# A change to a kernel

A Trainium2 kernel in raw Bass. Each change is traced through the code before it is run; then its result is given, and at the end why.

## The inputs

The reference program's inputs, by name, type and shape:

~~~text
x: float32 [128, 128, 128]
adj: float32 [128, 128, 128]
L0_gnn_Wq: float32 [128, 128]
L0_gnn_bq: float32 [128]
L0_gnn_Wk: float32 [128, 128]
L0_gnn_bk: float32 [128]
L0_gnn_Wv: float32 [128, 128]
L0_gnn_bv: float32 [128]
L0_gnn_Wo: float32 [128, 128]
L0_gnn_bo: float32 [128]
L0_ffn_Wr: float32 [128, 8]
L0_ffn_W1s: float32 [128, 512]
L0_ffn_b1s: float32 [512]
L0_ffn_W2s: float32 [512, 128]
L0_ffn_b2s: float32 [128]
L0_ffn_W1p: float32 [8, 128, 512]
L0_ffn_b1p: float32 [8, 512]
L0_ffn_W2p: float32 [8, 512, 128]
L0_ffn_b2p: float32 [8, 128]
~~~

## The kernel

This version passes the check below. Parts that the changes do not touch are left out, as marked.

~~~python
from contextlib import ExitStack
import concourse.bass as bass
from concourse import mybir
ALU = mybir.AluOpType
ACT = mybir.ActivationFunctionType
AX_X = mybir.AxisListType.X
F32 = mybir.dt.float32
U32 = mybir.dt.uint32
I32 = mybir.dt.int32
F16 = mybir.dt.float16
BF16 = mybir.dt.bfloat16
P = 128
NT = 128
GT = 4
NG = NT // GT
H = 8
HD = 16
VW = 2 * HD
HH = H // 2
NEG = -9000000000000000.0
EPS = 1e-5
# ... lines 22 to 27 left out
UT = GT * P
# ... lines 29 to 31 left out
ROW = P + 2
# ... lines 33 to 39 left out
XS = 64.0
WS = 64.0
HS = 16.0
def attention_phase(nc, ctx, d, x_res, x_rows, row_words, logits, rt, row_sent, xT_dram, slots_dram):
    def sb(name, shape, dt=F32):
        return ctx.enter_context(nc.sbuf_tensor(name, shape, dt))
    def ps(name, shape, dt=F32):
        return ctx.enter_context(nc.psum_tensor(name, shape, dt))
# ... lines 48 to 60 stand in the diff
    key = sb("key", [P, GT])
    pick = rt.pick
# ... lines 63 to 75 stand in the diff
    probs = sb("probs", [P, 2, H, P])
    pT = sb("pT", [P, 2, H, P])
# ... lines 78 to 85 stand in the diff
    rs1 = sb("rs1", [P, 2, GT])
    bn2 = sb("bn2", [P, GT, 6])
    mv2 = sb("mv2", [P, GT, 2])
    ve1 = sb("ve1", [P, GT])
    ve2 = sb("ve2", [P, GT])
# ... lines 91 to 95 left out
    S = ps("S", [P, 4, 512])
    PT = ps("PT", [P, HH, P])
    OD = ps("OD", [P, 512])
    ON = ps("ON", [P, 512])
    M0 = ps("M0", [P, 512])
    S_heads = S[:, :, 0:2 * P].rearrange("p r (e k) -> p r e k", e=2)
    RANK = ON[:, H * VW:H * VW + GT * E].rearrange("p (j e) -> p j e", e=E)
    ON_heads = ON[:, 0:H * VW].rearrange("p (h c) -> p h c", h=H)
# ... lines 104 to 113 stand in the diff
    s = {n: sem(n) for n in names}
    def wait(eng, name, count):
        if not (isinstance(count, int) and count <= 0):
# ... lines 117 to 131 stand in the diff
        return LAST.get((g, task), M0) if isinstance(g, int) else M0
    def m0_free(pe, task, g):
        at = [t[0] for t in M0_ORDER].index(task)
        while True:
            at -= 1
            if at < 0:
                at, g = len(M0_ORDER) - 1, g - 1
                if isinstance(g, int) and g < -1:
                    return
            _, off, emptied = M0_ORDER[at]
            if has(g, off):
                wait(pe, emptied, g - off + 1)
                return
    ids_set = sem("ids_set")
    scan_steps = sem("scan_steps")
    xT_stored = [sem("xT_stored0"), sem("xT_stored1")]
    last_turned = {NG - 2: sem("last_turned0"), NG - 1: sem("last_turned1")}
    def rows_turned(eng, g):
        if isinstance(g, int) and g in last_turned:
            eng.wait_ge(last_turned[g], GT * 16)
        else:
            wait(eng, "x2T_in", (g + 1) * GT * 16)
    NCONST = 13
    distance = probs[:, :, :, :].rearrange("p b h k -> p (b h k)").bitcast(I32)[:, 0:SCALE_COLS]
    phase = pT[:, :, :, :].rearrange("p b h k -> p (b h k)").bitcast(I32)[:, 0:SCALE_COLS]
# ... lines 157 to 235 stand in the diff
        step(-1, 1)
        step(0, 0)
        step(1, 1)
        step(2, 0)
        step(3, 1)
        with eng.Fori(2, NG // 2 - 1) as r:
            step(2 * r, 0)
            step(2 * r + 1, 1)
        step(NG - 2, 0)
        step(NG - 1, 1)
# ... lines 246 to 277 stand in the diff
            pool.tensor_scalar(ve2[:], mv2[:, :, 1], EPS, 1.0 / (XS * XS), ALU.add, ALU.mult).then_inc(s["ve2_done"], 1)
            wait(pool, "ve2_done", g + 1)
            pool.tensor_tensor(rs2s[:], ve2[:], half[:], ALU.pow).then_inc(s["rs2_done"], 1)
            pool.tensor_tensor(xc2[:], x_res[:, bass.ds(g * GT, GT), :], mv2[:, :, 0:1].to_broadcast([P, GT, P]),
                               ALU.subtract).then_inc(s["xc2_done"], 1)
            wait(pool, "rs2_done", g + 1)
            wait(pool, "xc2_done", g + 1)
# ... lines 285 to 300 stand in the diff
            pool.tensor_tensor(rows[:, :, 1], xc2[:], rows[:, :, 0], ALU.subtract).then_inc(s["split_done"], 1)
        def mask(g, q):
            pool.wait_ge(adj_loaded[q], (g // 2 + 1) * 16)
            wait(pool, "s_ps", (g - 1) * GT)
            pool.tensor_scalar(negmask[:, q], adj[:, q], 0.0, NEG, ALU.is_le, ALU.mult).then_inc(s["mask_ready"], 1)
        def scatter(g, j, paced=None):
# ... lines 307 to 320 stand in the diff
            late = has(g, 5) and g < NG
            if late:
                scatter(g - 5, 0, g * GT)
            if has(g, -1):
                mask(g + 1, (g + 1) % 2)
            if late:
                scatter(g - 5, 1, g * GT + 1)
            if has(g, -2):
# ... lines 329 to 334 stand in the diff
                scatter(g - 5, 3)
        for g in range(NG - 5, SENT):
            for j in range(GT):
                scatter(g, j)
# ... lines 339 to 351 stand in the diff
        dve.tensor_scalar(phase, distance, E - 1, None, ALU.bitwise_and).then_inc(scan_steps, 1)
        dve.wait_ge(scan_steps, 1)
        dve.tensor_scalar(rt.later[:], phase, 0.0, None, ALU.is_equal).then_inc(scan_steps, 1)
# ... lines 355 to 367 stand in the diff
            wait(dve, "xn_ready", g - 1)
            wait(dve, "aggr1", g)
            for j in range(GT):
                last = dve.bn_stats(bn1[:, j, :], x_res[:, g * GT + j, :])
            last.then_inc(s["bn1_done"], 1)
        def gather1(g, q):
            wait(dve, "bn1_done", g + 1)
            if not isinstance(g, int):
                dve.memset(turn[:], 0.0)
# ... lines 377 to 388 stand in the diff
            set_up(dve, g)
            wait(dve, "x2_done", g + 1)
            wait(dve, "aggr2", g)
            for j in range(GT):
                last = dve.bn_stats(bn2[:, j, :], x_res[:, g * GT + j, :])
            last.then_inc(s["bn2_done"], 1)
        def gather2(g):
            set_up(dve, g)
            wait(dve, "bn2_done", g + 1)
            wait(dve, "xs2_done", g)
            for j in range(GT):
                last = dve.bn_aggr(mv2[:, j, :], bn2[:, j, :])
            last.then_inc(s["aggr2"], 1)
        def normalise(t, g, q, j):
            wait(dve, "on_ps", t + 1)
            wait(dve, "norm_done", t)
            dve.reciprocal(rden[:], ON_heads[:, :, HD]).then_inc(s["rec_done"], 1)
            wait(dve, "rec_done", t + 1)
            if j == 0:
                wait(dve, "aT_ps", g - 1)
            dve.tensor_tensor(attn[:, q, j], ON_heads[:, :, 0:HD], rden[:].unsqueeze(2).to_broadcast([P, H, HD]),
                              ALU.mult).then_inc(s["norm_done"], 1)
        def softmax_shift(t, b):
            wait(dve, "s_ps", t + 1)
# ... lines 413 to 416 left out
            dve.tensor_tensor(probs[:, b].rearrange("p (r e) k -> p r e k", e=2), S_heads,
                              smax[:].rearrange("p (r e) -> p r e", e=2).unsqueeze(3).to_broadcast([P, 4, 2, P]),
                              ALU.subtract).then_inc(s["sub_done"], 1)
        def choose(g, q):
            set_up(dve, g)
            lg = logits[:, bass.ds(g * GT, GT), :]
            top = rt.top1[:, bass.ds(g * GT, GT)]
            keys = rt.keys[:].unsqueeze(1).to_broadcast([P, GT, E])
            wait(dve, "lg_sb", g + 1)
            dve.tensor_reduce(top, lg, AX_X, ALU.max).then_inc(s["top_done"], 1)
            set_up(dve, g)
            wait(dve, "top_done", g + 1)
            dve.tensor_tensor(eq[:], lg, top.unsqueeze(2).to_broadcast([P, GT, E]), ALU.is_equal).then_inc(s["eq_done"], 1)
            wait(dve, "eq_done", g + 1)
            dve.tensor_tensor(eq[:], eq[:], keys, ALU.mult).then_inc(s["keyed"], 1)
# ... lines 432 to 434 left out
            dve.tensor_tensor(pick[:, q, 0:GT], key[:].unsqueeze(2).to_broadcast([P, GT, E]), keys,
                              ALU.is_equal).then_inc(s["pick_done"], 1)
            set_up(dve, g)
            wait(dve, "pick_done", g + 1)
            dve.scalar_tensor_tensor(out=lg, in0=pick[:, q, 0:GT], scalar=-3.0e38, in1=lg,
                                     op0=ALU.mult, op1=ALU.add).then_inc(s["rest_done"], 1)
        def place(g, q, turned):
            wait(dve, "rank_ps", g + 1)
            wait(dve, "on_ps", turned)
            dve.tensor_tensor(eq[:], RANK, pick[:, q, 0:GT], ALU.mult).then_inc(s["slot_terms"], 1)
            with nc.allow_low_precision(reason="whole numbers up to 2048"):
                dve.tensor_reduce(count[:, 1 - q], pick[:, q].rearrange("p j e -> p e j"), AX_X, ALU.add).then_inc(s["counted"], 1)
            set_up(dve, g)
            wait(dve, "slot_terms", g + 1)
            with nc.allow_low_precision(reason="whole numbers below 2 ** 24"):
                dve.tensor_reduce(rt.pair_slot[:, bass.ds(g * GT, GT), 0], eq[:], AX_X, ALU.add).then_inc(s["slot_ready"], 1)
        def step(g, q):
            if isinstance(g, int) and g == -1:
                stats1(0, 0)
# ... lines 454 to 460 stand in the diff
                if has(t, 0, NT):
                    softmax_shift(t, j % 2)
                if j == 1 and has(g, 2):
                    residual(g - 2)
                if j == 3 and has(g, 4):
# ... lines 466 to 473 stand in the diff
                if j == 1 and has(g, 4):
                    choose(g - 4, q)
                if j == 0 and has(g, -2):
                    stats1(g + 2, q)
# ... lines 478 to 492 left out
                choose(g, g % 2)
                place(g, g % 2, NT)
        pair_blocks(dve, step)
        drain()
# ... lines 497 to 518 stand in the diff
            elif task == "lg":
                set_up(act, g)
                wait(act, "lg_ps", g + 1)
                act.activation(logits[:, bass.ds(g * GT, GT), :], M0[:, 0:GT * E].rearrange("p (j e) -> p j e", e=E),
                               ACT.Copy, scale=1.0 / (XS * WS)).then_inc(s["lg_sb"], 1)
        def keep_transposed(t, half):
            wait(act, "pt_ps", 2 * t + half + 1)
            if half == 0:
                wait(act, "pv_ps", t - 1)
            return PT[:, :, :]
# ... lines 529 to 536 stand in the diff
                    act.activation(pT[:, (j - 1) % 2, 0:HH], keep_transposed(t - 1, 0), ACT.Copy).then_inc(s["pt_sb"], 1)
                if a and has(a[1]):
                    evac(*a)
                if has(t, 1, NT):
                    act.activation(pT[:, (j - 1) % 2, HH:H], keep_transposed(t - 1, 1), ACT.Copy).then_inc(s["pt_sb"], 1)
                if has(t, 0, NT):
                    wait(act, "sub_done", t + 1)
                    pr = probs[:, j % 2]
                    act.activation(pr, pr, ACT.Exp).then_inc(s["exp_done"], 1)
# ... lines 546 to 551 stand in the diff
            evac("aT", NG - 2, 0)
            act.activation(pT[:, 1, HH:H], keep_transposed(NT - 1, 1), ACT.Copy).then_inc(s["pt_sb"], 1)
            for t in (NT - 2, NT - 1):
                wait(act, "pv_ps", t + 1)
                act.activation(oT[:], OD[:, 0:2 * P].rearrange("p (a t) -> p a t", a=2), ACT.Copy).then_inc(s["o_sb"], 1)
            evac("aT", NG - 1, 1)
            for g in range(NG - 3, NG):
                evac("lg", g, g % 2)
        pair_blocks(act, step)
        drain()
# ... lines 562 to 585 stand in the diff
                bank = last_bank(g, task)
                if bank is not M0:
                    wait(pe, "sub_done", NT)
                else:
                    m0_free(pe, task, step_g)
                for j in range(GT):
                    mm = pe.transpose(bank[:, j * P:(j + 1) * P], attn[:, q, j].rearrange("p h c -> p (h c)"), ident[:])
                mm.then_inc(s["aT_ps"], 1)
            elif task == "out":
                wait(pe, "aT_sb", g + 1)
# ... lines 596 to 603 stand in the diff
                if isinstance(g, int) and g >= NG - 3:
                    wait(pe, "lg_sb", g)
                else:
                    m0_free(pe, task, step_g)
                for j in range(GT):
                    for n, (a, b) in enumerate(((0, 0), (0, 1), (1, 0))):
                        mm = pe.matmul(M0[:, j * E:(j + 1) * E], xT[:, q, a, j * P:(j + 1) * P],
                                       wr16[:, b], start=n == 0, stop=n == 2)
                mm.then_inc(s["lg_ps"], 1)
        def rank(g, q, tiles):
# ... lines 614 to 616 left out
            pe.matmul(RANK, rt.before[:], pick[:, q, 0:GT], start=True, stop=False)
            pe.matmul(RANK, rt.ones[:], pick[:, q, GT].unsqueeze(1).to_broadcast([P, GT, E]), start=False, stop=False)
            for j in range(GT - 1):
                mm = pe.matmul(RANK[:, j + 1:GT], rt.ones[:], pick[:, q, j].unsqueeze(1).to_broadcast([P, GT - 1 - j, E]),
                               start=False, stop=j == GT - 2)
            mm.then_inc(s["rank_ps"], 1)
        def step(g, q):
# ... lines 624 to 635 stand in the diff
                        rows = slice(32 * r, 32 * r + 32)
                        pe.matmul(S_heads[:, r], QT[rows, q, j * P:(j + 1) * P], KT[rows, q, :, j * P:(j + 1) * P],
                                  start=True, stop=False)
                    for r in range(4):
                        mm = pe.matmul(S_heads[:, r], identb[:], negmask[:, q, j].unsqueeze(1).to_broadcast([P, 2, P]),
                                       start=False, stop=True)
                    mm.then_inc(s["s_ps"], 1)
                if j == 3 and has(g, 4):
                    rank(g - 4, q, min(t - 3, NT) if isinstance(t, int) else t - 3)
                if tasks[0] and has(tasks[0][1]):
                    m0_task(*tasks[0], g)
                if has(t, 1, NT):
                    wait(pe, "exp_done", t)
                    wait(pe, "pt_sb", 2 * (t - 1))
                    for h in range(HH):
                        mm = pe.transpose(PT[:, h], probs[:, (j - 1) % 2, h], ident[:])
                    mm.then_inc(s["pt_ps"], 1)
                if has(t, 3, NT):
                    wait(pe, "o_sb", t - 2)
                    wait(pe, "norm_done", t - 3)
# ... lines 656 to 662 stand in the diff
                    for h in range(HH):
                        mm = pe.transpose(PT[:, h], probs[:, (j - 1) % 2, HH + h], ident[:])
                    mm.then_inc(s["pt_ps"], 1)
                if has(t, 2, NT):
                    vq, vj = (q, j - 2) if j >= 2 else (1 - q, j + 2)
                    if vj == 0:
                        wait(pe, "v_sb", g + 1)
                    wait(pe, "pt_sb", 2 * (t - 1))
                    wait(pe, "o_sb", t - 2)
                    for a in range(2):
                        for r in range(HH):
                            mm = pe.matmul(OD[VW * r:VW * r + VW, a * P:(a + 1) * P], V[:, vq, vj, HH * a + r],
                                           pT[:, j % 2, HH * a + r], start=True, stop=True)
                    mm.then_inc(s["pv_ps"], 1)
                if tasks[2] and has(tasks[2][1]):
                    m0_task(*tasks[2], g)
        def turn_probs(half):
# ... lines 680 to 684 left out
            for h in range(HH):
                mm = pe.transpose(PT[:, h], probs[:, 1, half * HH + h], ident[:])
            mm.then_inc(s["pt_ps"], 1)
        def turn_output(t):
            wait(pe, "o_sb", t + 1)
            wait(pe, "norm_done", t)
            for a in range(2):
                mm = pe.transpose(ON[:, a * P:(a + 1) * P], oT[:, a], ident[:])
            mm.then_inc(s["on_ps"], 1)
        def times_V(t):
            wait(pe, "pt_sb", 2 * (t + 1))
            wait(pe, "o_sb", t)
            for a in range(2):
                for r in range(HH):
                    mm = pe.matmul(OD[VW * r:VW * r + VW, a * P:(a + 1) * P], V[:, 1, t % GT, HH * a + r],
                                   pT[:, t % 2, HH * a + r], start=True, stop=True)
            mm.then_inc(s["pv_ps"], 1)
        def drain():
            turn_probs(0)
            turn_output(NT - 3)
            m0_task("aT", NG - 2, 0, NG)
# ... lines 706 to 711 left out
            m0_task("aT", NG - 1, 1, NG)
            m0_task("out", NG - 1, 1, NG)
            for g in range(NG - 4, NG):
                rank(g, g % 2, NT)
                if g + 1 < NG:
                    m0_task("lg", g + 1, (g + 1) % 2, NG)
        pair_blocks(pe, step)
        drain()
def router_phase(nc, ctx, d, f, rt, logits, row_words, row_sent, xT_dram, slots_dram):
    def sb(name, shape, dt=F32):
        return ctx.enter_context(nc.sbuf_tensor(name, shape, dt))
    def sem(name):
        return ctx.enter_context(nc.semaphore(name))
    CH = 8
    CT = NT // CH
# ... lines 727 to 737 left out
    w_loaded = [sem("w_loaded0"), sem("w_loaded1")]
    w_scaled, w_hi, w_lo = sem("w_scaled"), sem("w_hi"), sem("w_lo")
    c_loaded, b2_loaded = sem("c_loaded"), sem("b2_loaded")
    biases_ps, biases_sb = sem("biases_ps"), sem("biases_sb")
    routed, diff_ready, exp2_ready = sem("routed"), sem("diff_ready"), sem("exp2_ready")
    pick2_ready, counts_ps, counts_sb, ranks_ps = sem("pick2_ready"), sem("counts_ps"), sem("counts_sb"), sem("ranks_ps")
    second_ids = sem("second_ids")
# ... lines 745 to 748 left out
    def _(sp):
# ... lines 750 to 752 left out
        sp.dma_start(f.ident[:], d["ident"]).then_inc(c_loaded, 16)
        sp.dma_start(bias_rows[0:E * FC], d["b1p"].rearrange("e (c p) -> (e c) p", p=P)).then_inc(c_loaded, 16)
        sp.dma_start(bias_rows[E * FC:EA * FC], d["b1s"].rearrange("(c p) -> c p", p=P)).then_inc(c_loaded, 16)
        sp.dma_start(f.b2s[:], d["b2s"].unsqueeze(0).to_broadcast([P, P])).then_inc(b2_loaded, 16)
        for u in range(2):
            sp.dma_start(f.xT[:, u].unsqueeze(1), xT_dram[u:u + 1].rearrange("o p a t -> p o a t"))\
                .then_inc(f.xT_ready[u], 16)
    @block.scalar
    def _(act):
        for n, parts in enumerate(shared_parts):
            st = f.hid[:, n]
            act.wait_ge(w_loaded[n], 16)
            act.activation(st, st, ACT.Copy, scale=WS).then_inc(w_scaled, 1)
            act.wait_ge(w_scaled, n + 1)
            act.activation(parts[0], st, ACT.Copy).then_inc(w_hi, 1)
        act.wait_ge(biases_ps, 1)
        act.activation(f.biases[:, :, :], f.B6[:, 0:NB].rearrange("p (e c) -> p e c", c=FC), ACT.Copy).then_inc(biases_sb, 1)
# ... lines 770 to 773 left out
    def _(pool):
        for g in range(SENT, KEPT):
            if g == KEPT - 1:
                for n, parts in enumerate(shared_parts):
                    pool.wait_ge(w_hi, n + 1)
                    pool.tensor_tensor(parts[1], f.hid[:, n], parts[0], ALU.subtract).then_inc(w_lo, 1)
            for j in range(GT):
                pool.wait_ge(row_sent[j], 16 * g)
                pool.indirect_dma_start(slots_dram, bass.IndirectOffsetOnAxis(ap=rt.pair_slot[:, g * GT + j, 0:1], axis=0),
# ... lines 783 to 789 left out
    def _(pe):
        pe.wait_ge(c_loaded, 16 * 3)
        pe.transpose(f.B6[:, 0:NB], bias_rows[:], f.ident[0:NB, 0:NB]).then_inc(biases_ps, 1)
        pe.wait_ge(biases_sb, 1)
        pe.wait_ge(pick2_ready, 1)
        for c in range(CH):
            mm = pe.matmul(chunk_counts[:, c:c + 1], pick2[:, c * CT:(c + 1) * CT, :].rearrange("p t e -> p (t e)"),
                           rt.ones[:, 0:1], start=True, stop=True)
        mm.then_inc(counts_ps, 1)
        for b in range(2):
            pe.matmul(R[:, b], rt.before[:], pick2[:, b * NT // 2:(b + 1) * NT // 2, :].rearrange("p t e -> p (t e)"),
                      start=True, stop=False)
            pe.matmul(R_tiles[:, b * NT // 2:(b + 1) * NT // 2], rt.ones[:], counts1.unsqueeze(1).to_broadcast([P, NT // 2, E]),
# ... lines 803 to 810 left out
        pe.matmul(totals, rt.ones[:], counts1, start=True, stop=False)
        for c in range(CH):
            mm = pe.matmul(totals, counts[:, c], rt.later[:, NT * E:(NT + 1) * E], start=False, stop=c == CH - 1)
        mm.then_inc(ranks_ps, 1)
    @block.vector
    def _(dve):
# ... lines 817 to 827 left out
        dve.tensor_tensor(diff[:], m2[:], rt.top1[:], ALU.subtract).then_inc(diff_ready, 1)
# ... lines 829 to 833 left out
        dve.tensor_copy(counts, chunk_counts.unsqueeze(2).to_broadcast([P, CH, P])).then_inc(counts_sb, 1)
# ... lines 835 to 840 left out
class Ffn:
    def __init__(self, nc, ctx, logits):
        def ps(name, shape, dt=F32):
            return ctx.enter_context(nc.psum_tensor(name, shape, dt))
        def sb(name, shape, dt=F32):
            return ctx.enter_context(nc.sbuf_tensor(name, shape, dt))
# ... lines 847 to 859 left out
        self.xT = sb("xTu", [P, 2, 2, UT], F16)
        self.ident = sb("ident_f", [P, P])
    def semaphores(self, nc, ctx, kind):
        def sem(name):
            return ctx.enter_context(nc.semaphore(f"{name}_{kind}"))
# ... lines 865 to 870 left out
    def bank(self, b, c):
# ... lines 872 to 874 left out
    def hidden(self, pe, u, e, b, w=UT):
        for c in range(FC):
# ... lines 877 to 879 left out
            for n, (k, m) in enumerate(((0, 0), (0, 1), (1, 0))):
                mm = pe.matmul(self.bank(b, c)[:, 0:w], self.w1[:, k, :, c * P:(c + 1) * P][:, e, :], self.xT[:, b, m, 0:w],
                               start=n == 0, stop=n == 2)
            mm.then_inc(self.z_ps, 1)
    def output(self, pe, u, e, b, w=UT):
# ... lines 885 to 887 left out
        for j in range(w // P):
            for c in range(FC):
                for n, (k, m) in enumerate(((0, 0), (0, 1), (1, 0))):
                    mm = pe.matmul(self.Y[:, b % 2, j], self.piece(b)[:, k, c, j * P:(j + 1) * P], self.w2[:, m, :, c][:, e, :],
                                   start=c == 0 and n == 0, stop=c == FC - 1 and n == 2)
        mm.then_inc(self.y_ps, 1)
    def activate(self, act, u, bias, b, w=UT):
# ... lines 895 to 899 left out
        for c in range(FC):
# ... lines 901 to 905 left out
            act.activation(self.hid[:, c, 0:w], self.bank(b, c)[:, 0:w], ACT.Gelu, bias=bias[:, c:c + 1],
                           scale=1.0 / (XS * WS)).then_inc(self.gelu_done, 1)
# ... lines 908 to 919 left out
def shared_phase(nc, ctx, d, f, rt, x_res, pair_weight, x_rows, row_words, row_sent, xT_dram, slots_dram):
    def sb(name, shape, dt=F32):
        return ctx.enter_context(nc.sbuf_tensor(name, shape, dt))
    def sem(name):
        return ctx.enter_context(nc.semaphore(name))
# ... lines 925 to 939 left out
    last = sb("last", [P, E])
    stride = sb("stride", [P, E])
    whole = sb("whole", [P, E + 1])
# ... lines 943 to 1033 left out
    def _(dve):
# ... lines 1035 to 1039 left out
        def add(u, b):
            dve.wait_ge(f.y_ps, u + 1)
            xg = x_res[:, u * GT:(u + 1) * GT, :]
# ... lines 1043 to 1119 left out
def routed_phase(nc, ctx, d, f, x_rows, unit_expert, unit_start, slots_dram, pairs_dram):
    def sem(name):
        return ctx.enter_context(nc.semaphore(name))
# ... lines 1123 to 1127 left out
    f.xT = spare[:, 0:NIN * 2 * UT].rearrange("p (n a t) -> p n a t", n=NIN, a=2)
# ... lines 1129 to 1232 left out
def combine_phase(nc, ctx, x_res, pair_weight, pairs_dram, out):
    def sem(name):
        return ctx.enter_context(nc.semaphore(name))
    CT = 8
# ... lines 1237 to 1270 left out
class Routing:
    def __init__(self, nc, ctx):
        def sb(name, shape, dt=F32):
            return ctx.enter_context(nc.sbuf_tensor(name, shape, dt))
# ... lines 1275 to 1279 left out
        self.ones = sb("ones16", [P, P], F16)
        self.before = sb("before16", [P, P], F16)
# ... lines 1282 to 1286 left out
def build(nc, d, out):
    xT_dram = nc.dram_tensor("xT_dram", (NG, P, 2, UT), F16).ap()
    slots_dram = nc.dram_tensor("slots_dram", (BLANK + UT, ROW), U32).ap()
    pairs_dram = nc.dram_tensor("pairs_dram", (TOP * NT * P, P), F32).ap()
    with ExitStack() as whole:
        def sb(name, shape, dt=F32, ctx=whole):
            return ctx.enter_context(nc.sbuf_tensor(name, shape, dt))
        x_res = sb("x_res", [P, NT, P])
        pair_weight = sb("pair_weight", [P, NT, TOP])
        with ExitStack() as mid:
            logits = sb("logits", [P, NT, E], ctx=mid)
            rt = Routing(nc, mid)
            x_rows = sb("x_rows", [P, NT, 2 * ROW], F16, ctx=mid)
# ... lines 1300 to 1341 left out
~~~

## The check

Each version is built for the chip and then run in the instruction-level simulator with its race detector on. The run must end, and the outputs must be finite and agree with the reference within bounds. A version can fail by a data race, a semaphore race, a deadlock, NaN or inf, wrong values, a read of memory that it has not written, or a refusal by the build. The simulator fills memory that was never written with NaN and refuses most reads of bytes that still belong to an earlier tile.

## Change 1, to the kernel above

~~~diff
--- before.py
+++ after.py
@@ -48,13 +48,15 @@
     def sem(name):
         return ctx.enter_context(nc.semaphore(name))
     ident = sb("ident", [P, P])
-    ident16 = sb("ident16", [P, P], F16)
     identb = sb("identb", [P, P], BF16)
-    ones = sb("ones", [P, P])
-    wq, wk, wv, wo = (sb(n, [P, P]) for n in ("wq", "wk", "wv", "wo"))
+    wo = sb("wo", [P, P])
     wr = sb("wr", [P, E])
     wr64 = sb("wr64", [P, E])
     wr16 = sb("wr16", [P, 2, E], F16)
+    wq16, wk16, wv16 = (sb(n, [P, 2, P], F16) for n in ("wq16", "wk16", "wv16"))
+    sel = sb("sel", [P, P], BF16)
+    bias3 = sb("bias3", [P, P], BF16)
+    parity_s = sb("parity_s", [P, 2])
     cols = sb("cols", [P, 3])
     parity = sb("parity", [P, 2])
     eq = sb("eq", [P, GT, E])
@@ -63,13 +65,11 @@
     count = pick[:, :, GT]
     qb = sb("qb", [P, 1])
     kb = sb("kb", [P, 2])
-    bv_mat = sb("bv_mat", [P, P])
-    bo_rows = sb("bo_rows", [P, P])
-    out_bias = sb("out_bias", [P, P])
     adj = sb("adj", [P, 2, GT, P])
     negmask = sb("negmask", [P, 2, GT, P], BF16)
     xn = sb("xn", [P, GT, P])
-    xnT = sb("xnT", [P, GT * P])
+    xn16 = sb("xn16", [P, GT, 2, P], F16)
+    xnT = sb("xnT", [P, 2, 2, GT * P], F16)
     QT = sb("QT", [P, 2, GT * P])
     KT = sb("KT", [P, 2, 2, GT * P])
     V = sb("V", [P, 2, GT, H, VW])
@@ -78,8 +78,10 @@
     oT = sb("oT", [P, 2, P])
     attn = sb("attn", [P, 2, GT, H, HD])
     attnT = sb("attnT", [P, GT * P])
-    xc2 = sb("xc2", [P, GT, P])
-    x16 = sb("x16", [P, GT, 2, P], F16)
+    wq, wk, wv, bias_rest, bo_rows, bv_mat, out_bias, ones = (
+        attn[:, n // GT, n % GT].rearrange("p h c -> p (h c)") for n in range(2 * GT))
+    before = attnT[:, 0:P]
+    xc2 = xn
     xT = sb("xT", [P, 2, 2, GT * P], F16)
     bn1 = sb("bn1", [P, GT, 6])
     mv1 = sb("mv1", [P, 2, GT, 2])
@@ -104,10 +106,12 @@
     consts = sem("consts")
     prep = sem("prep")
     bias_ps = sem("bias_ps")
+    w_halves = sem("w_halves")
+    bias_steps = sem("bias_steps")
     x_loaded = [sem("x_loaded0"), sem("x_loaded1")]
     adj_loaded = [sem("adj_loaded0"), sem("adj_loaded1")]
-    names = ["bn1_done", "aggr1", "xn_ready", "mask_ready", "bias_added", "xT_ps", "xT_sb", "q_ps", "q_sb",
-             "k_ps", "k_sb", "k_even", "v_ps", "v_sb", "aT_ps", "aT_sb", "out_ps", "x2_done", "bn2_done", "aggr2", "rs1_done", "rs2_done", "ve1_done", "ve2_done", "rows_kept", "xc1_done", "xc2_done",
+    names = ["bn1_done", "aggr1", "xn_ready", "xhi_done", "xsplit_done", "xnT_in", "mask_ready", "q_ps", "q_sb",
+             "k_ps", "k_sb", "v_ps", "v_sb", "aT_ps", "aT_sb", "out_ps", "x2_done", "bn2_done", "aggr2", "rs1_done", "rs2_done", "ve1_done", "ve2_done", "xc1_done", "xc2_done",
              "xs2_done", "hi_done", "split_done", "x2T_in", "lg_ps", "lg_sb",
              "top_done", "eq_done", "keyed", "key_done", "pick_done", "rest_done", "rank_ps", "counted", "slot_terms", "slot_ready",
              "s_ps", "max_done", "sub_done", "exp_done", "pt_ps", "pt_sb", "pv_ps", "o_sb", "on_ps", "rec_done", "norm_done"]
@@ -117,15 +121,12 @@
             eng.wait_ge(s[name], count)
     def set_up(eng, g):
         if not isinstance(g, int):
-            eng.wait_ge(prep, 4)
-    LAST_ROWS = {NG - 2: xnT, NG - 1: QT[:, 1]}
-    def rows16(g):
-        if isinstance(g, int) and g in LAST_ROWS:
-            return LAST_ROWS[g][:, :].bitcast(F16).rearrange("p (j a c) -> p j a c", j=GT, a=2)
-        return x16[:]
+            eng.wait_ge(prep, 3)
+    def row_halves(g):
+        return x_rows[:, g * GT:(g + 1) * GT, 0:2 * P].rearrange("p j (a c) -> p j a c", a=2)
     def has(g, off=0, n=NG):
         return not isinstance(g, int) or 0 <= g - off < n
-    M0_ORDER = [("aT", 2, "aT_sb"), ("out", 2, "x2_done"), ("xT", -1, "xT_sb"),
+    M0_ORDER = [("aT", 2, "aT_sb"), ("out", 2, "x2_done"),
                 ("Q", -1, "q_sb"), ("K", -1, "k_sb"), ("V", -1, "v_sb"), ("lg", 3, "lg_sb")]
     LAST = {(NG - 2, "aT"): S[:, 0], (NG - 2, "out"): S[:, 1], (NG - 1, "aT"): S[:, 2], (NG - 1, "out"): S[:, 3]}
     def last_bank(g, task):
@@ -157,79 +158,62 @@
     nc_block = ctx.enter_context(nc.Block())
     @nc_block.sync
     def _(sp):
-        for dst, src in ((ident[:], d["ident"]), (parity[:], d["parity"]), (wq[:], d["Wq"]), (wk[:], d["Wk"]),
-                         (wv[:], d["Wv"]), (wo[:], d["Wo"]), (wr[:], d["Wr"]),
+        for dst, src in ((ident[:], d["ident"]), (parity[:], d["parity"]), (wq, d["Wq"]), (wk, d["Wk"]),
+                         (wv, d["Wv"]), (wo[:], d["Wo"]), (wr[:], d["Wr"]),
                          (cols[:, 0:1], d["bq"].unsqueeze(1)), (cols[:, 1:2], d["bk"].unsqueeze(1)),
                          (cols[:, 2:3], d["bv"].unsqueeze(1)),
-                         (bo_rows[:], d["bo"].unsqueeze(0).to_broadcast([P, P])),
+                         (bo_rows, d["bo"].unsqueeze(0).to_broadcast([P, P])),
                          (rt.keys[:], d["rank_key"].unsqueeze(0).to_broadcast([P, E])),
-                         (xc2[:, 0], d["before"])):
+                         (before, d["before"])):
             sp.dma_start(dst, src).then_inc(consts, 16)
-        def load_x(g, q):
-            if not isinstance(g, int) or g >= 2:
-                sp.wait_ge(x_loaded[q], g // 2 * 16 if isinstance(g, int) else (g - q) * 8)
-            sp.dma_start(x_res[:, bass.ds(g * GT, GT), :],
-                         d["x"][bass.ds(g * GT, GT)].rearrange("b t c -> t b c")).then_inc(x_loaded[q], 16)
-        def load_adj(g, q):
+        def load_x(g):
+            if g >= 2:
+                sp.wait_ge(x_loaded[g % 2], g // 2 * 16)
+            sp.dma_start(x_res[:, g * GT:(g + 1) * GT, :],
+                         d["x"][g * GT:(g + 1) * GT].rearrange("b t c -> t b c")).then_inc(x_loaded[g % 2], 16)
+        def load_adj(g):
             wait(sp, "mask_ready", g - 1)
-            sp.dma_start(adj[:, q], d["adj"][bass.ds(g * GT, GT)].rearrange("b t c -> t b c")).then_inc(adj_loaded[q], 16)
-        def store_xT(g, q):
+            sp.dma_start(adj[:, g % 2], d["adj"][g * GT:(g + 1) * GT].rearrange("b t c -> t b c")).then_inc(adj_loaded[g % 2], 16)
+        def store_xT(g):
             rows_turned(sp, g)
-            sp.dma_start(xT_dram[bass.ds(g, 1)].rearrange("o p a t -> p o a t"),
-                         xT[:, q].unsqueeze(1)).then_inc(xT_stored[q], 16)
-        def keep_rows(g):
+            sp.dma_start(xT_dram[g:g + 1].rearrange("o p a t -> p o a t"), xT[:, g % 2].unsqueeze(1)).then_inc(xT_stored[g % 2], 16)
+        def turn_rows(g):
             wait(sp, "split_done", g + 1)
-            sp.dma_start(x_rows[:, bass.ds(g * GT, GT), 0:2 * P], rows16(g).rearrange("p j a c -> p j (a c)"))\
-                .then_inc(s["rows_kept"], 16)
-        def turn_rows(g, q):
-            done = last_turned[g] if isinstance(g, int) and g in last_turned else s["x2T_in"]
+            wait(sp, "lg_ps", g - 1)
+            if g >= 2:
+                sp.wait_ge(xT_stored[g % 2], g // 2 * 16)
             for j in range(GT):
-                sp.dma_start_transpose(xT[:, q, :, j * P:(j + 1) * P], rows16(g)[:, j].rearrange("p a c -> p (a c)"))\
-                    .then_inc(done, 16)
-        load_x(0, 0)
-        load_adj(0, 0)
-        load_x(1, 1)
-        load_adj(1, 1)
-        for g in range(2, 6):
-            load_x(g, g % 2)
-            load_adj(g, g % 2)
-        load_x(6, 0)
-        load_x(7, 1)
-        keep_rows(0)
-        turn_rows(0, 0)
-        with sp.Fori(3, NG // 2 - 1) as r:
-            load_adj(2 * r, 0)
-            load_x(2 * r + 2, 0)
-            store_xT(2 * r - 6, 0)
-            keep_rows(2 * r - 5)
-            turn_rows(2 * r - 5, 1)
-            load_adj(2 * r + 1, 1)
-            load_x(2 * r + 3, 1)
-            store_xT(2 * r - 5, 1)
-            keep_rows(2 * r - 4)
-            turn_rows(2 * r - 4, 0)
-        load_adj(NG - 2, 0)
-        store_xT(NG - 8, 0)
-        keep_rows(NG - 7)
-        turn_rows(NG - 7, 1)
-        load_adj(NG - 1, 1)
-        store_xT(NG - 7, 1)
-        keep_rows(NG - 6)
-        turn_rows(NG - 6, 0)
-        for g in range(NG - 6, NG - 2):
-            if g + 1 == NG - 2:
-                keep_rows(g + 1)
-                store_xT(g, g % 2)
-                turn_rows(g + 1, (g + 1) % 2)
-            else:
-                store_xT(g, g % 2)
-                keep_rows(g + 1)
-                turn_rows(g + 1, (g + 1) % 2)
-        keep_rows(NG - 1)
-        turn_rows(NG - 1, 1)
-        store_xT(NG - 2, 0)
-        store_xT(NG - 1, 1)
-        sp.wait_ge(s["rows_kept"], 16 * NG)
+                sp.dma_start_transpose(xT[:, g % 2, :, j * P:(j + 1) * P], x_rows[:, g * GT + j, 0:2 * P])\
+                    .then_inc(last_turned[g] if g in last_turned else s["x2T_in"], 16)
+        def turn_normed(g):
+            wait(sp, "xsplit_done", g + 1)
+            wait(sp, "v_ps", g - 1)
+            for j in range(GT):
+                sp.dma_start_transpose(xnT[:, g % 2, :, j * P:(j + 1) * P], xn16[:, j].rearrange("p a c -> p (a c)"))\
+                    .then_inc(s["xnT_in"], 16)
+        for g in range(3):
+            load_x(g)
+            load_adj(g)
+        load_x(3)
+        turn_normed(0)
+        turn_normed(1)
+        for g in range(3, 6):
+            load_adj(g)
+            load_x(g + 1)
+            turn_normed(g - 1)
+        load_x(7)
+        turn_rows(0)
+        for g in range(6, NG + 5):
+            if g < NG:
+                load_adj(g)
+            if g + 2 < NG:
+                load_x(g + 2)
+            store_xT(g - 6)
+            if g - 1 < NG:
+                turn_normed(g - 1)
+            turn_rows(g - 5)
+        store_xT(NG - 2)
+        store_xT(NG - 1)
         sp.wait_ge(xT_stored[0], 16 * NG // 2)
         sp.wait_ge(xT_stored[1], 16 * NG // 2)
     def pair_blocks(eng, step):
@@ -246,32 +230,30 @@
     @nc_block.gpsimd
     def _(pool):
         pool.wait_ge(consts, 16 * NCONST)
-        pool.memset(ones[:], 1.0).then_inc(prep, 1)
+        pool.memset(ones, 1.0).then_inc(prep, 1)
         pool.memset(V[:, :, :, :, HD:VW], 1.0).then_inc(prep, 1)
         pool.memset(half[:], -0.5)
-        pool.tensor_copy(ident16[:], ident[:]).then_inc(prep, 1)
+        pool.memset(sel[:], 1.0 / 32)
+        pool.memset(bias3[:], 0.0)
         pool.tensor_copy(identb[:], ident[:]).then_inc(prep, 1)
         pool.iota(distance, [[1, SCALE_COLS]], base=0, channel_multiplier=-1).then_inc(ids_set, 1)
         def norm1(g, q):
             wait(pool, "aggr1", g + 1)
-            wait(pool, "xT_ps", g)
-            pool.tensor_scalar(ve1[:], mv1[:, q, :, 1], EPS, None, ALU.add).then_inc(s["ve1_done"], 1)
+            pool.tensor_scalar(ve1[:], mv1[:, q, :, 1], EPS, 1.0 / (XS * XS), ALU.add, ALU.mult).then_inc(s["ve1_done"], 1)
             wait(pool, "ve1_done", g + 1)
             pool.tensor_tensor(rs1[:, q], ve1[:], half[:], ALU.pow).then_inc(s["rs1_done"], 1)
             xg = x_res[:, bass.ds(g * GT, GT), :]
-            pool.wait_ge(s["rs1_done"], 1)
+            wait(pool, "xsplit_done", g)
+            wait(pool, "xhi_done", g)
             pool.tensor_tensor(xn[:], xg, mv1[:, q, :, 0:1].to_broadcast([P, GT, P]),
                                ALU.subtract).then_inc(s["xc1_done"], 1)
             wait(pool, "rs1_done", g + 1)
             wait(pool, "xc1_done", g + 1)
             pool.tensor_tensor(xn[:], xn[:], rs1[:, q].unsqueeze(2).to_broadcast([P, GT, P]),
                                ALU.mult).then_inc(s["xn_ready"], 1)
-            set_up(pool, g)
-            wait(pool, "xn_ready", g + 1)
-            if isinstance(g, int) and g == 0:
-                pool.wait_ge(prep, 11)
-            pool.tensor_tensor(xg, xg, out_bias[:].unsqueeze(1).to_broadcast([P, GT, P]),
-                               ALU.add).then_inc(s["bias_added"], 1)
+        def low_half(g):
+            wait(pool, "xhi_done", g + 1)
+            pool.tensor_tensor(xn16[:, :, 1], xn[:], xn16[:, :, 0], ALU.subtract).then_inc(s["xsplit_done"], 1)
         def split(g):
             wait(pool, "aggr2", g + 1)
             wait(pool, "split_done", g)
@@ -285,16 +267,7 @@
             pool.tensor_tensor(xc2[:], xc2[:], rs2s[:].unsqueeze(2).to_broadcast([P, GT, P]),
                                ALU.mult).then_inc(s["xs2_done"], 1)
             set_up(pool, g)
-            rows = rows16(g)
-            if g in LAST_ROWS:
-                wait(pool, "v_ps", NG)
-                wait(pool, "s_ps", NT)
-            else:
-                wait(pool, "x2T_in", g * GT * 16)
-                wait(pool, "rows_kept", 16 * g)
-            wait(pool, "lg_ps", g - 1)
-            if g >= 2:
-                pool.wait_ge(xT_stored[g % 2], g // 2 * 16)
+            rows = row_halves(g)
             wait(pool, "xs2_done", g + 1)
             pool.tensor_copy(rows[:, :, 0], xc2[:]).then_inc(s["hi_done"], 1)
             wait(pool, "hi_done", g + 1)
@@ -307,14 +280,16 @@
             if paced is not None and paced < NT:
                 wait(pool, "s_ps", paced + 1)
             wait(pool, "slot_ready", g + 1)
-            wait(pool, "rows_kept", 16 * (g + 1))
+            wait(pool, "split_done", g + 1)
             if g:
                 pool.wait_ge(row_sent[j], 16 * g)
             pool.indirect_dma_start(slots_dram, bass.IndirectOffsetOnAxis(ap=rt.pair_slot[:, g * GT + j, 0:1], axis=0),
                                     row_words[:, g * GT + j, :], None).then_inc(row_sent[j], 16)
         mask(0, 0)
         norm1(0, 0)
+        low_half(0)
         norm1(1, 1)
+        low_half(1)
         pool.iota(row_words[:, :, P:P + 2], [[1, NT], [NT * P, TOP]], base=0, channel_multiplier=NT).then_inc(ids_set, 1)
         pool.wait_ge(ids_set, 2)
         for g in range(NG + 3):
@@ -329,6 +304,8 @@
                 norm1(g + 2, g % 2)
             if late:
                 scatter(g - 5, 2)
+            if has(g, -2):
+                low_half(g + 2)
             if has(g, 2):
                 split(g - 2)
             if late:
@@ -339,13 +316,20 @@
     @nc_block.vector
     def _(dve):
         dve.wait_ge(consts, 16 * NCONST)
-        dve.wait_ge(prep, 4)
+        dve.wait_ge(prep, 3)
         dve.tensor_scalar(wr64[:], wr[:], WS, None, ALU.mult).then_inc(prep, 1)
-        dve.tensor_scalar(bv_mat[:], ones[:], cols[:, 2:3], None, ALU.mult).then_inc(prep, 1)
+        dve.tensor_scalar(parity_s[:], parity[:], 1.0 / (XS * WS), None, ALU.mult).then_inc(prep, 1)
+        dve.tensor_scalar(bv_mat, ones, cols[:, 2:3], None, ALU.mult).then_inc(prep, 1)
         dve.tensor_scalar(qb[:], cols[:, 0:1], 0.25, None, ALU.mult).then_inc(prep, 1)
         dve.tensor_scalar(kb[:], parity[:], cols[:, 1:2], None, ALU.mult).then_inc(prep, 1)
         dve.wait_ge(prep, 8)
         dve.tensor_copy(wr16[:, 0], wr64[:]).then_inc(prep, 1)
+        for w, w16 in ((wq, wq16), (wk, wk16), (wv, wv16)):
+            dve.tensor_scalar(w16[:, 0], w, WS, None, ALU.mult).then_inc(w_halves, 1)
+        dve.wait_ge(w_halves, 3)
+        for w, w16 in ((wq, wq16), (wk, wk16), (wv, wv16)):
+            dve.scalar_tensor_tensor(out=w16[:, 1], in0=w, scalar=WS, in1=w16[:, 0],
+                                     op0=ALU.mult, op1=ALU.subtract).then_inc(w_halves, 1)
         dve.wait_ge(prep, 9)
         dve.tensor_tensor(wr16[:, 1], wr64[:], wr16[:, 0], ALU.subtract).then_inc(prep, 1)
         dve.wait_ge(ids_set, 1)
@@ -355,13 +339,28 @@
         dve.wait_ge(scan_steps, 2)
         dve.scalar_tensor_tensor(out=rt.later[:], in0=distance, scalar=float(E), in1=rt.later[:],
                                  op0=ALU.is_ge, op1=ALU.mult).then_inc(scan_steps, 1)
-        dve.tensor_copy(rt.before[:], xc2[:, 0]).then_inc(scan_steps, 1)
+        dve.tensor_copy(rt.before[:], before).then_inc(scan_steps, 1)
         dve.memset(rt.ones[:], 1.0).then_inc(scan_steps, 1)
         dve.tensor_scalar(rt.base[:], rt.keys[:], -float(REGION), float(E * REGION), ALU.mult, ALU.add).then_inc(scan_steps, 1)
         dve.wait_ge(scan_steps, 6)
         dve.tensor_scalar(count[:, 0], rt.base[:], 1.0 / P, None, ALU.mult).then_inc(s["counted"], 1)
+        bias_parts = 0
         dve.wait_ge(bias_ps, 1)
-        dve.tensor_tensor(out_bias[:], M0[:, 0:P], bo_rows[:], ALU.add).then_inc(prep, 1)
+        dve.tensor_tensor(out_bias, M0[:, 0:P], bo_rows, ALU.add).then_inc(prep, 1)
+        dve.wait_ge(prep, 11)
+        for n, low in enumerate((0, 32, 64)):
+            rows = slice(low, low + 32)
+            rest = out_bias
+            for m in range(n):
+                dve.tensor_copy(bias3[rows], rest[rows]).then_inc(bias_steps, 1)
+                bias_parts += 1
+                dve.wait_ge(bias_steps, bias_parts)
+                dve.tensor_tensor(bias_rest[rows], rest[rows], bias3[rows], ALU.subtract).then_inc(bias_steps, 1)
+                bias_parts += 1
+                dve.wait_ge(bias_steps, bias_parts)
+                rest = bias_rest
+            dve.tensor_copy(bias3[rows], rest[rows]).then_inc(bias_steps, 1)
+            bias_parts += 1
         def stats1(g, q):
             set_up(dve, g)
             dve.wait_ge(x_loaded[q], (g // 2 + 1) * 16 if isinstance(g, int) else (g - q) * 8 + 16)
@@ -377,12 +376,9 @@
             for j in range(GT):
                 last = dve.bn_aggr(mv1[:, q, j, :], bn1[:, j, :])
             last.then_inc(s["aggr1"], 1)
-        def keep_K(g, q):
-            wait(dve, "k_ps", g + 1)
-            dve.tensor_scalar(KT[:, q, 0], M0[:, :], parity[:, 0:1], kb[:, 0:1], ALU.mult, ALU.add).then_inc(s["k_even"], 1)
         def residual(g, bank=M0):
             wait(dve, "out_ps", g + 1)
-            wait(dve, "bias_added", g + 1)
+            wait(dve, "xc1_done", g + 1)
             xg = x_res[:, bass.ds(g * GT, GT), :]
             dve.tensor_tensor(xg, bank[:, :].rearrange("p (j c) -> p j c", j=GT), xg, ALU.add).then_inc(s["x2_done"], 1)
         def stats2(g):
@@ -454,7 +450,6 @@
                 gather1(0, 0)
                 stats1(1, 1)
                 gather1(1, 1)
-                keep_K(0, 0)
                 return
             for j in range(GT):
                 t = g * GT + j
@@ -466,8 +461,6 @@
                     place(g - 4, q, min(t - 2, NT) if isinstance(t, int) else t - 2)
                 if has(t, 3, NT):
                     normalise(t - 3, g if j == 3 else g - 1, q if j == 3 else 1 - q, (j - 3) % GT)
-                if j == 2 and has(g, -1):
-                    keep_K(g + 1, 1 - q)
                 if j == 3 and has(g, 2):
                     stats2(g - 2)
                     gather2(g - 2)
@@ -497,22 +490,24 @@
     @nc_block.scalar
     def _(act):
         act.wait_ge(prep, 8)
+        def high_half(g):
+            wait(act, "xn_ready", g + 1)
+            wait(act, "xnT_in", g * GT * 16)
+            act.activation(xn16[:, :, 0], xn[:], ACT.Copy).then_inc(s["xhi_done"], 1)
         def evac(task, g, q):
-            if task == "xT":
-                wait(act, "xT_ps", g + 1)
-                act.activation(xnT[:], M0[:, :], ACT.Copy).then_inc(s["xT_sb"], 1)
-            elif task == "Q":
+            if task == "Q":
                 wait(act, "q_ps", g + 1)
-                act.activation(QT[:, q], M0[:, :], ACT.Identity, bias=qb[:], scale=0.25).then_inc(s["q_sb"], 1)
+                act.activation(QT[:, q], M0[:, :], ACT.Identity, bias=qb[:], scale=0.25 / (XS * WS)).then_inc(s["q_sb"], 1)
             elif task == "K":
                 wait(act, "k_ps", g + 1)
-                wait(act, "k_even", g + 1)
-                act.activation(KT[:, q, 1], M0[:, :], ACT.Identity, bias=kb[:, 1:2],
-                               scale=parity[:, 1:2]).then_inc(s["k_sb"], 1)
+                for e in range(2):
+                    last = act.activation(KT[:, q, e], M0[:, :], ACT.Identity, bias=kb[:, e:e + 1], scale=parity_s[:, e:e + 1])
+                last.then_inc(s["k_sb"], 1)
             elif task == "V":
                 wait(act, "v_ps", g + 1)
                 act.activation(V[:, q, :, :, 0:HD].rearrange("p j h c -> p (j h) c"),
-                               M0[:, :].rearrange("p (j c) -> p j c", c=HD), ACT.Copy).then_inc(s["v_sb"], 1)
+                               M0[:, :].rearrange("p (j c) -> p j c", c=HD), ACT.Copy,
+                               scale=1.0 / (XS * WS)).then_inc(s["v_sb"], 1)
             elif task == "aT":
                 wait(act, "aT_ps", g + 1)
                 act.activation(attnT[:], last_bank(g, task)[:, :], ACT.Copy).then_inc(s["aT_sb"], 1)
@@ -529,8 +524,11 @@
         def step(g, q):
             for j in range(GT):
                 t = g * GT + j
-                b = {0: ("lg", g - 4, q), 1: None, 2: ("xT", g + 1, 1 - q), 3: ("K", g + 1, 1 - q)}[j]
-                a = {0: ("aT", g - 2, q), 1: None, 2: ("Q", g + 1, 1 - q), 3: ("V", g + 1, 1 - q)}[j]
+                b = {0: ("lg", g - 4, q), 1: None, 2: ("Q", g + 1, 1 - q), 3: ("K", g + 1, 1 - q)}[j]
+                a = {0: ("aT", g - 2, q), 1: None, 2: None, 3: ("V", g + 1, 1 - q)}[j]
+                if isinstance(g, int) and g == -1 and j == 0:
+                    high_half(0)
+                    high_half(1)
                 if b and has(b[1]):
                     evac(*b)
                 if has(t, 1, NT):
@@ -546,6 +544,8 @@
                 if has(t, 2, NT):
                     wait(act, "pv_ps", t - 1)
                     act.activation(oT[:], OD[:, 0:2 * P].rearrange("p (a t) -> p a t", a=2), ACT.Copy).then_inc(s["o_sb"], 1)
+                if j == 3 and has(g, -2) and not (isinstance(g, int) and g < 0):
+                    high_half(g + 2)
         def drain():
             evac("lg", NG - 4, 0)
             act.activation(pT[:, 1, 0:HH], keep_transposed(NT - 1, 0), ACT.Copy).then_inc(s["pt_sb"], 1)
@@ -562,24 +562,27 @@
     @nc_block.tensor
     def _(pe):
         pe.wait_ge(prep, 8)
-        pe.matmul(M0[:, 0:P], bv_mat[:], wo[:], start=True, stop=True).then_inc(bias_ps, 1)
+        pe.matmul(M0[:, 0:P], bv_mat, wo[:], start=True, stop=True).then_inc(bias_ps, 1)
         pe.wait_ge(prep, 11)
+        pe.wait_ge(w_halves, 6)
+        pe.wait_ge(bias_steps, 9)
+        def halves():
+            return enumerate(((0, 0), (0, 1), (1, 0)))
         def m0_task(task, g, q, step_g):
-            if task == "xT":
-                wait(pe, "xn_ready", g + 1)
+            if task in "QK":
+                if task == "Q":
+                    wait(pe, "xnT_in", (g + 1) * GT * 16)
                 m0_free(pe, task, step_g)
-                for j in range(GT):
-                    mm = pe.transpose(M0[:, j * P:(j + 1) * P], xn[:, j], ident[:])
-                mm.then_inc(s["xT_ps"], 1)
-            elif task in "QK":
-                m0_free(pe, task, step_g)
-                mm = pe.matmul(M0[:, :], (wq if task == "Q" else wk)[:], xnT[:], start=True, stop=True)
+                w16 = wq16 if task == "Q" else wk16
+                for n, (k, m) in halves():
+                    mm = pe.matmul(M0[:, :], w16[:, k], xnT[:, q, m], start=n == 0, stop=n == 2)
                 mm.then_inc(s["q_ps" if task == "Q" else "k_ps"], 1)
             elif task == "V":
                 m0_free(pe, task, step_g)
-                wait(pe, "k_even", g + 1)
                 for j in range(GT):
-                    mm = pe.matmul(M0[:, j * P:(j + 1) * P], xnT[:, j * P:(j + 1) * P], wv[:], start=True, stop=True)
+                    for n, (k, m) in halves():
+                        mm = pe.matmul(M0[:, j * P:(j + 1) * P], xnT[:, q, m, j * P:(j + 1) * P], wv16[:, k],
+                                       start=n == 0, stop=n == 2)
                 mm.then_inc(s["v_ps"], 1)
             elif task == "aT":
                 wait(pe, "norm_done", (g + 1) * GT)
@@ -596,8 +599,10 @@
                 bank = last_bank(g, task)
                 if bank is M0:
                     m0_free(pe, task, step_g)
+                pe.matmul(bank[:, :].rearrange("p (j c) -> p j c", j=GT), sel[:],
+                          bias3[:].unsqueeze(1).to_broadcast([P, GT, P]), start=True, stop=False)
                 for j in range(GT):
-                    mm = pe.matmul(bank[:, j * P:(j + 1) * P], attnT[:, j * P:(j + 1) * P], wo[:], start=True, stop=True)
+                    mm = pe.matmul(bank[:, j * P:(j + 1) * P], attnT[:, j * P:(j + 1) * P], wo[:], start=False, stop=j == GT - 1)
                 mm.then_inc(s["out_ps"], 1)
             elif task == "lg":
                 rows_turned(pe, g)
@@ -624,12 +629,11 @@
             for j in range(GT):
                 t = g * GT + j
                 tasks = {0: (None, ("aT", g - 2, q), None), 1: (None, ("out", g - 2, q), None),
-                         2: (("xT", g + 1, 1 - q), ("Q", g + 1, 1 - q), ("K", g + 1, 1 - q)),
+                         2: (("Q", g + 1, 1 - q), ("K", g + 1, 1 - q), None),
                          3: (None, ("V", g + 1, 1 - q), ("lg", g - 3, 1 - q))}[j]
                 if has(t, 0, NT):
                     if j == 0:
                         wait(pe, "k_sb", g + 1)
-                        wait(pe, "k_even", g + 1)
                         wait(pe, "mask_ready", g + 1)
                     wait(pe, "sub_done", t)
                     for r in range(4):
@@ -656,7 +660,7 @@
                     for a in range(2):
                         mm = pe.transpose(ON[:, a * P:(a + 1) * P], oT[:, a], ident[:])
                     mm.then_inc(s["on_ps"], 1)
-                if has(tasks[1][1]):
+                if tasks[1] and has(tasks[1][1]):
                     m0_task(*tasks[1], g)
                 if has(t, 1, NT):
                     wait(pe, "pt_sb", 2 * (t - 1) + 1)
~~~

### Trace

1. The diff, in order.
 - Buffers: `ident16`, `ones`, `xc2`, `x16` and others go. fp16 weight halves, `sel`, `bias3`, `parity_s` and `xn16` arrive, and `xnT` becomes double fp16.
 - Aliases: eight constants lie in `attn`, `before` in `attnT`, and `xc2 = xn`.
 - Semaphores: `w_halves`, `bias_steps`, `xhi_done`, `xsplit_done` and `xnT_in` are added. `rows_kept`, `bias_added`, `xT_ps`, `xT_sb` and `k_even` go.
 - `rows16` becomes `row_halves` in `x_rows`, and the M0 order loses "xT".
 - SP: all unrolled, with `turn_normed` new and the store loop rewritten.
 - Pool: `low_half` is new and `norm1`, `split`, `scatter` change waits.
 - DVE: weight halves and `bias3`; `keep_K` goes.
 - ACT: `high_half` is new, K makes two activations, scales change.
 - PE: three-term products and the bias matmul in "out".

2. `prep` count. Pool gives 3 (`ones`, `V`, `identb`). DVE adds `wr64`, `parity_s`, `bv_mat`, `qb`, `kb`, making 8, then `wr16` halves at 9 and 10 and `out_bias` at 11. The waits of 3, 8, 9 and 11 agree. `sel` and `bias3` are set before `identb` on Pool; each core takes its instructions in order and completion needs all eight cores, so prep 3 covers both memsets.

3. `bias_steps` count. n=0 gives 1, n=1 gives 2+1, n=2 gives 4+1: total 9, as PE waits. Rows 0-31 hold the first bf16 part, 32-63 the second, 64-95 the third, and 96-127 stay zero. The factor 1/32 over 32 equal rows restores the sum. The values match.

4. Does an alias get overwritten too early? `attn` is first written by `normalise(0)`, after DVE waited `bias_ps` and after it used the weights. `bias3` was read out of `bias_rest` by the same in-order engine, and PE waits `bias_steps` 9 and `w_halves` 6 before any score. `attnT` is first written by `evac("aT", 0)`, which follows `norm_done`, so `before` has been copied. These close.

5. `xc2 = xn` on Pool. At iteration g the order is `norm1(g+2)`, `low_half(g+2)`, `split(g-2)`. `low_half` waits `xhi_done` g+3, so ACT has read `xn`. `split` waits `ve2_done` of an instruction issued after `low_half` before it writes `xc2`. The next `norm1` waits `ve1_done`, issued after the last read of `xc2`. Closed.

6. `xn16` and `xnT`. `high_half(1)` waits `xnT_in` 64, which `turn_normed(0)` gives as four DMAs of 16. `turn_normed(1)` needs `xsplit_done` 2, hence that 64, so groups never mix on the semaphore. `turn_normed(2)` waits `v_ps` 1 before refilling half 0, and V(0) follows Q(0) and K(0) on PE. For g=31, `v_ps` 30 covers V(29). The halves are safe.

7. M0. In step g, Q waits `x2_done` g-1, K waits `q_sb` g+2, V waits `k_sb`, lg waits `v_sb`, and aT waits `lg_sb`. ACT evacuates Q at the start of j=2 and K at the start of j=3, both after the PE work they need. In "out" the bf16 product with `start=True` covers the whole bank and the four fp32 products add to it, so no bit is cleared midway. K's second activation carries the increment on a FIFO engine, so both reads are done. Residual's wait on `xc1_done` protects Pool's read of `x_res`.

8. Does SP deadlock? At SP iteration g, `turn_normed(g-1)` needs Pool iteration g-3 and ACT step g-3. `turn_rows(g-5)` needs `split(g-5)` at Pool iteration g-3. PE step s needs `turn_rows(s-3)`, issued at SP iteration s+2 behind `turn_normed(s+1)`, whose ACT half is in step s-1. No cycle appears.

9. `turn_rows` reads `x_rows[:, g*GT+j, 0:2*P]` with a pitch of 260 fp16 = 520 bytes, so offsets between rows are multiples of 8 bytes. The Trainium skill's DMA page lists 32-byte SBUF alignment for the transpose. Whether this binds the source side as well as the destination is not settled there. The destination slices of `xT` are 256 bytes apart. This remains open as a minor risk.

10. The store loop: `for g in range(6, NG + 5)` with NG = 128/4 = 32 runs g = 6..36. First trip: `store_xT(0)`, `turn_rows(1)`. Middle trip g=20: `store_xT(14)`, `turn_rows(15)`. Last trip g=36: `store_xT(30)`, `turn_rows(31)`. After the loop stand `store_xT(NG - 2)` = `store_xT(30)` and `store_xT(31)`. Group 30 is therefore stored twice. The old code stored up to NG-3 in its loop, then 30 and 31 once each.

11. Does anything order the two stores of group 30? Each calls `rows_turned(sp, 30)`, a wait on `last_turned[30]` ≥ 64, which is already met before the first. Between them `turn_rows(31)` waits `split_done` 32, `lg_ps` 30 and `xT_stored[1]` ≥ 240. None of these waits covers the first store of 30, which increments `xT_stored[0]`. Both DMAs write `xT_dram[30]`. The Trainium skill's DMA page says that two DMAs, even on one queue and engine, are not ordered in their writes; only the completion semaphore orders them. So two writes of the same DRAM bytes are unordered. The values are equal, so the result is not wrong, yet it is a write-write race.

12. The semaphore side: `xT_stored[0]` receives 17 × 16 = 272, and the final wait is `16 * NG // 2` = 256. With 240 from groups 0..28, the first store of 30 makes up the 256 and the second takes the count to 272.

13. Weighing: the arithmetic, aliases and M0 chain hold. The double store and its unordered DRAM write are present on every schedule. The alignment question is weaker. The forecast is a data race on `xT_dram[30]`, with some chance that the detector reports the semaphore instead or takes one queue's writes as ordered.

Verdict before the run: it fails with a data race (chance of passing: 21 in 100).

### Result

The version failed with a data race.

~~~text
RaceCondition: Single-core race (core 0)
WRITE(xT_dram) without proper synchronization with prior op WRITE(xT_dram) that updates xT_stored0 to 256, but this WRITE only waited on xT_stored0 >= 240. Both are SDMA packets (numbered per (queue, engine) ring, over the whole run, in the order their producers registered them): prior is packets on HWDGE queue of SP (qSPDynamicHW) engines 0,1,2,3,4,5,6,7,8,9,10,11,12,13,14,15 (#359 on engine 0); current is packets on HWDGE queue of SP (qSPDynamicHW) engines 0,1,2,3,4,5,6,7,8,9,10,11,12,13,14,15 (#364 on engine 0): same ring (engine 0), but no packet from #359 up to (not including) #364 carrie [cut]
Prior Instruction I-653 :  SP DMACopy wait:S[last_turned0]>=64 out=[dt.float16@xT_dram_set+3932160:[[1024, 128], [1, 1024]]] in=[dt.float16@xT_set:[[2048, 128], [1, 1024]]] queue=qSPDynamicHW mode=Copy oob_is_err=True cce_op=AluOpType.bypass single_packet=False ant_dge_precooked=True  update:S[xT_stored0]+=16
Current Instruction I-662 :  SP DMACopy wait:S[last_turned0]>=64 out=[dt.float16@xT_dram_set+3932160:[[1024, 128], [1, 1024]]] in=[dt.float16@xT_set:[[2048, 128], [1, 1024]]] queue=qSPDynamicHW mode=Copy oob_is_err=True cce_op=AluOpType.bypass single_packet=False ant_dge_precooked=True  update:S[xT_stored0]+=16
~~~

## Trying a fix

Steps 10 and 11 found it. I-653 is the loop's `store_xT(30)`, raising `xT_stored0` to 256; I-662 is `store_xT(NG - 2)` behind the loop, covered only to 240. Offset 3932160 is 30 × 131072. One store must go; the loop's trip covers group 30. The message is cut.

~~~diff
--- before.py
+++ after.py
@@ -213,5 +213,4 @@
                 turn_normed(g - 1)
             turn_rows(g - 5)
-        store_xT(NG - 2)
         store_xT(NG - 1)
         sp.wait_ge(xT_stored[0], 16 * NG // 2)
~~~

The loop then stores groups 0 to 30 once each and the tail stores 31. Each half gets 16 stores, so both final waits of 256 are exact, and the waits of 240 before `turn_rows(30)` and `turn_rows(31)` still count 15 stores. The patch adds no wait and the remaining stores still reach every count waited for, hence no deadlock. What remains is a fault hidden behind the early stop: wrong values, or a race in a later phase over the new aliases. That risk is modest. Chance of passing: 85 in 100.

The patched version passed the check.

The run confirms that the extra `store_xT(NG - 2)` was the fault and that nothing hidden behind it fails the check; the patched version was not run on a chip. Deleting the call cures the fault, since the second write is gone rather than ordered. It adds no wait and gives up no overlap and no part of the change. The loop and its tail store no other group twice.

## Why change 1 failed

The deciding rule is the one on the Trainium skill's DMA page: a shared queue or engine does not order the writes of two DMAs, and only a completion semaphore does. Before the change no such wait was needed, because each group was stored once, to bytes of its own.

The two writes carry equal bytes, so by themselves they would leave right data.

The trace in hindsight. The forecast of the trace was right. Step 10 decided it by running the loop to its last trip and finding group 30 stored again after it; step 11 checked each wait between the stores. Both hold, and so does the count of 272 in step 12.

The result settles the doubt in step 13 whether the detector takes one queue's writes as ordered: it does not. The patched version's final wait counts every store of its half, since 16 × 16 = 256. Step 9's alignment doubt stands in the patched version too; the simulator did not object, and for a chip it stays open.

To carry over. When a rewritten loop takes over calls that an epilogue used to make, list the indices of its last trip beside the calls left after it, and compare the total increments with the final wait.
